# A change to a kernel

A Trainium2 kernel in raw Bass. Each change is traced through the code before it is run; then its result is given, and at the end why.

## The inputs

The reference program's inputs, by name, type and shape:

~~~text
L0_attn_x: float32 [8, 512, 512]
L0_attn_w_qkv: float32 [512, 1536]
L0_attn_w_o: float32 [512, 512]
L0_ffn_ln1_w: float32 [512]
L0_ffn_ln2_w: float32 [512]
L0_ffn_kv_d_w: float32 [512, 128]
L0_ffn_q_d_w: float32 [512, 128]
L0_ffn_k_u_w: float32 [128, 256]
L0_ffn_v_u_w: float32 [128, 512]
L0_ffn_q_u_w: float32 [128, 256]
L0_ffn_rope_k_w: float32 [512, 256]
L0_ffn_rope_q_w: float32 [128, 256]
L0_ffn_o_w: float32 [512, 512]
L0_ffn_sh_gate: float32 [512, 256]
L0_ffn_sh_up: float32 [512, 256]
L0_ffn_sh_down: float32 [256, 512]
L0_ffn_r_gate: float32 [7, 512, 256]
L0_ffn_r_up: float32 [7, 512, 256]
L0_ffn_r_down: float32 [7, 256, 512]
L0_ffn_router_w: float32 [512, 7]
L0_ffn_router_b: float32 [7]
~~~

## The kernel

This version passes the check below. Parts that the changes do not touch are left out, as marked.

~~~python
# ... lines 1 to 3 stand in the diff
from concourse import mybir
F32 = mybir.dt.float32
F32R = mybir.dt.float32r
BF16 = mybir.dt.bfloat16
U32 = mybir.dt.uint32
ALU = mybir.AluOpType
ACT = mybir.ActivationFunctionType
P = 128
D = 512
CT = D // P
T = 512
TT = T // P
NH = 16
HD = D // NH
GH = P // HD
NG = NH // GH
RD = HD // 2
LAT = D // 4
FF = 256
FT = FF // P
NR = 7
# ... lines 25 to 30 left out
OUTS = NG + 1
# ... lines 32 to 35 left out
class Ring:
    def __init__(self, tensor, filled, freed, names):
        self.tensor, self.filled, self.freed = tensor, filled, freed
        self.n = len(freed)
        assert len(set(names)) == len(names)
        self.number = {name: k for k, name in enumerate(names)}
    def at(self, name):
        return self.number[name] % self.n
    def bank(self, name):
        return self.tensor[:, self.at(name), :]
    def full(self, name):
        return self.filled, self.number[name] + 1
    def empty(self, name):
        return self.freed[self.at(name)], self.number[name] // self.n
    def out(self, name):
        return self.freed[self.at(name)], self.number[name] // self.n + 1
    def release(self, name):
# ... lines 53 to 58 stand in the diff
    end_layer = core_of(f)[1] if ends else None
# ... lines 60 to 79 stand in the diff
    if g == 2:
        steps = []
# ... lines 82 to 164 stand in the diff
            yield step, *which
def attention_layers(nc, x, weights, tables, ln1_w, x1_out, xin_kept, h_out, x_slots, blocks):
    w_qkv, w_o, kv_d, q_d, k_u, v_u, q_u, rope_k, rope_q, o_w = weights
    cores = 2 * blocks
    order = list(attention_order(cores))
    with ExitStack() as ctx:
        def sb(name, shape, dt=F32):
            return ctx.enter_context(nc.sbuf_tensor(name, shape, dt))
# ... lines 173 to 177 left out
        wqkv = sb("wqkv", [P, CT, 3 * D])
        wo = sb("wo", [P, 2, CT, D])
        wlat = sb("wlat", [P, CT, 2, LAT])
        wku = sb("wku", [P, NH * RD])
        wvu = sb("wvu", [P, D])
        wq2 = sb("wq2", [P, NH, 2, RD])
        wkr = sb("wkr", [P, CT, NH * RD])
        rope1 = sb("rope1", [P, TT, 2, HD])
        rope2 = sb("rope2", [P, TT, 2, RD])
        ln1w = sb("ln1w", [P, CT])
        ident = sb("ident", [P, P])
        ones = sb("ones", [P, HD])
        minus_half = sb("minus_half", [P, TT])
# ... lines 191 to 198 stand in the diff
        parts = sb("parts", [P, 4, T], F32R)
        stacks = [sb(f"stacks{n}", [P, 2, GH, T], F32R) for n in range(STACKS)]
        probs = sb("probs", [P, 2, GH, T])
        outT = sb("outT", [P, OUTS, T])
        total = sb("total", [P, T])
        whole = sb("whole", [P, T])
# ... lines 205 to 216 left out
        middle = ring("middle", 2, list(middle_fills(order)))
# ... lines 218 to 238 left out
        xr_done = semaphore("xr_done")
# ... lines 240 to 244 left out
        plain_done = semaphore("plain_done")
        rotated = semaphore("rotated")
        high_done = semaphore("high_done")
# ... lines 248 to 260 left out
        out_done = semaphore("out_done")
        def number_in_layer(c):
            return core_of(c)[0]
        def second_before(n):
            return sum(core_of(m // NG)[1] for m in range(n))
        with nc.Block() as block:
            @block.sync
            def _(sp):
                in_rows = "o (t p) c -> p (o t) c"
                by_c = "(c p) n -> p c n"
                def load_weights():
# ... lines 272 to 282 left out
                    sp.dma_start(wkr[:, :, :], rope_k.rearrange(by_c, p=P)).then_inc(rest_in, 16)
                    sp.dma_start(wo[:, 1], o_w.rearrange(by_c, p=P)).then_inc(rest_in, 16)
                    sp.wait_ge(consts, N_CONSTS)
                def stack(n):
                    sp.wait_ge(high_done, 2 * (n + 1))
                    sp.wait_ge(*middle.out(("qT", n)))
                    sp.wait_ge(*middle.out(("kT", n)))
                    if n >= STACKS:
                        sp.wait_ge(st_filled, GH * TT * (n - STACKS + 1))
                    for h in range(GH):
                        for s, chosen in enumerate((slice(0, 2), slice(2, 0, -1), slice(0, 4, 3))):
                            sp.dma_start(stacks[n % STACKS][s * HD:(s + 1) * HD, :, h, :].bitcast(F32),
                                         parts[h * HD:(h + 1) * HD, chosen, :].bitcast(F32))\
                              .then_inc(stacked[n % STACKS][h], 16)
# ... lines 297 to 310 left out
                def repeat_inverses(n):
                    sp.wait_ge(gathered, 16 * GH * (n + 1))
                    if n > 0:
                        sp.wait_ge(out_done, n)
# ... lines 315 to 318 left out
                def rows_free(c):
                    f = c - 2
                    if f >= 0 and core_of(f)[1] == 0:
                        sp.wait_ge(xin_stored, 16 * (number_in_layer(f) + 1))
                    if f >= 0 and core_of(f)[1] == 1:
                        sp.wait_ge(h_stored, 16 * (number_in_layer(f) + 1))
                def load_rows(c):
                    s, a = core_of(c - 1)
# ... lines 327 to 329 left out
                    source = (x, xin_kept)[a]
                    sp.dma_start(rows[:, :, :], source[s:s + 1, :, :].rearrange(in_rows, p=P)).then_inc(rows_in, 16)
# ... lines 332 to 338 stand in the diff
                    sp.wait_ge(x1_done, TT * (s + 1))
                    sp.dma_start(x1_out[s:s + 1, :, :].rearrange(in_rows, p=P), rows[:, :, :]).then_inc(x1_stored, 16)
                def store_xin(f):
                    s = core_of(f)[0]
                    sp.wait_ge(xin_done, TT * (s + 1))
                    sp.dma_start(xin_kept[s:s + 1, :, :].rearrange(in_rows, p=P), rows[:, :, :])\
# ... lines 345 to 360 stand in the diff
                        gather_inverses(*which)
                    if step == "RI":
# ... lines 363 to 365 left out
                    if step == "XS":
# ... lines 367 to 369 left out
                    if step == "HS":
# ... lines 371 to 375 left out
            def _(pool):
                pool.memset(ones[:, :], 1.0).then_inc(consts, 1)
                pool.memset(minus_half[:, :], -0.5).then_inc(consts, 1)
                pool.memset(ident[:, :], 0.0).then_inc(consts_step, 1)
# ... lines 380 to 393 left out
                def y_root(f, t):
                    k = TT * core_of(f)[0] + t
                    pool.wait_ge(meanvar_done[1], k + 1)
                    pool.tensor_scalar(padded[:, 1, t, 0:1], meanvar[:, 1, t, 1:2], EPS, None, ALU.add)\
                        .then_inc(padded_done[1], 1)
                    pool.tensor_scalar(minus_mean[:, 0, t, :], meanvar[:, 1, t, 0:1], -1.0, None, ALU.mult)\
                        .then_inc(padded_done[1], 1)
                    pool.wait_ge(padded_done[1], 2 * (k + 1))
                    pool.tensor_tensor(rstd[:, 1, t, 0:1], padded[:, 1, t, 0:1], minus_half[:, 0:1], ALU.pow)\
                        .then_inc(rstd_done[1], 1)
                    pool.wait_ge(rstd_done[1], k + 1)
                    pool.tensor_tensor(shift[:, 0, t, 0:1], minus_mean[:, 0, t, :], rstd[:, 1, t, 0:1], ALU.mult)\
                        .then_inc(shift_done[0], 1)
                def x1_roots(f, t):
# ... lines 408 to 411 left out
                    pool.tensor_scalar(padded[:, 2, t, 1:2], meanvar[:, 2, t, 1:2], 1.0 + EPS, EPS * EPS,
                                       ALU.mult, ALU.add).then_inc(padded_done[2], 1)
# ... lines 414 to 421 left out
                def add_rotated(n, which):
                    a = core_of(n // NG)[1]
                    pool.wait_ge(cos_done, 2 * n + which + 1)
                    pool.wait_ge(*middle.out((("q", "k")[which], n)))
                    mine = qk[:, n % NG, which, :, :]
                    if a == 0:
                        mine = mine.rearrange("p t d -> p (t d)")
                        pool.tensor_tensor(mine, mine, turned[:, which, :], ALU.add).then_inc(rotated, 1)
                    else:
                        mine = mine.rearrange("p t (h s d) -> p (t h) s d", h=GH, s=2)[:, :, 1, :]
                        sin_part = turned[:, which, 0:T // 2].rearrange("p (t d) -> p t d", d=RD)
                        pool.tensor_tensor(mine, mine, sin_part, ALU.add).then_inc(rotated, 1)
# ... lines 434 to 437 left out
                                       base=0, pattern=[[0, GH], [1, P]], channel_multiplier=-1)\
                        .then_inc(causal, 1)
# ... lines 440 to 457 stand in the diff
                        close(*which)
            @block.scalar
            def _(act):
# ... lines 461 to 473 stand in the diff
                        act.wait_ge(negmax_in[n % 2], 16 * (n // 2))
                    act.wait_ge(*score.full(name))
                    act.activation(negmax[:, n % 2, :], score.bank(name)[0:GH * TT, 0:P], ACT.Copy,
                                   scale=-1.0).then_inc(score.release(name), 1)
# ... lines 478 to 482 left out
                def exps(n, j, h):
# ... lines 484 to 487 left out
                    first, width = (P, P) if j == TT - 1 else (0, T - P * j)
                    act.wait_ge(st_filled, u + 1)
                    act.activation(probs[:, m % 2, h, 0:width], scoresT[:, u % ST_BANKS, first:first + width],
                                   ACT.Exp, scale=SCALE).then_inc(exp_done, 1)
                def take_output(n):
                    if n > 0:
                        act.wait_ge(sums_spread, 16 * GH * n)
                        act.wait_ge(out_done, n)
                    act.wait_ge(pv_done, TT * (n + 1))
                    act.activation(total[:, :], sum_ps[:, :], ACT.Copy)
                    act.activation(whole[:, :], out_ps[:, :], ACT.Copy).then_inc(taken, 1)
                def norm_y(f, t):
                    act.wait_ge(shift_done[0], TT * core_of(f)[0] + t + 1)
                    act.activation(normed[:, t, :], normed[:, t, :], ACT.Identity,
                                   bias=shift[:, 0, t, 0:1], scale=rstd[:, 1, t, 0:1]).then_inc(y_normed, 1)
                def rms_rows(f, t):
                    act.wait_ge(shift_done[1], TT * core_of(f)[0] + t + 1)
                    act.activation(normed[:, t, :], rows[:, t, :], ACT.Identity,
                                   bias=shift[:, 1, t, 1:2], scale=rstd[:, 2, t, 1:2]).then_inc(xr_done, 1)
                def norm_rows(f, t):
                    if t == 0:
                        act.wait_ge(x1_stored, 16 * (core_of(f)[0] + 1))
                    act.activation(rows[:, t, :], rows[:, t, :], ACT.Identity,
                                   bias=shift[:, 1, t, 0:1], scale=rstd[:, 2, t, 0:1]).then_inc(xin_done, 1)
                def clear(k):
                    CLEAR = T - 2 * P
                    act.dma_start(x_slots[k:k + 1, :, :].rearrange("k p (j c) -> p (k j) c", c=CLEAR),
                                  mask[:, 0:CLEAR].unsqueeze(1).to_broadcast([P, TT * D // CLEAR, CLEAR]))\
# ... lines 516 to 518 left out
                for step, *which in order:
                    if step == "T":
                        take_high(*which)
                    if step == "O":
                        take_output(*which)
                        if which[0] < NR * blocks:
                            clear(*which)
                    if step == "ST":
# ... lines 527 to 542 stand in the diff
                        rms_rows(*which)
                    if step == "XI":
# ... lines 545 to 553 stand in the diff
                for n in range(STACKS):
                    dve.memset(stacks[n][ROWMAX:ROWMAX + 1, 1, :, :].bitcast(F32), 1.0).then_inc(consts, 1)
# ... lines 556 to 560 left out
                def first_stats(p, t):
                    s = core_of(p)[0]
                    dve.wait_ge(normed_in, 16 * (s + 1))
                    take_stats(0, s, t, normed[:, t, :])
                def first_norm(p, t):
                    dve.wait_ge(rstd_done[0], core_of(p)[0] + 1)
                    dve.tensor_scalar(normed[:, t, :], normed[:, t, :], meanvar[:, 0, t, 0:1], rstd[:, 0, t, 0:1],
                                      ALU.subtract, ALU.mult).then_inc(first_normed, 1)
                def rotate(n, which):
                    a = core_of(n // NG)[1]
                    r = 2 * n + which
                    name = ("q", "k")[which], n
                    dve.wait_ge(*middle.full(name))
                    if r >= 2:
                        dve.wait_ge(rotated, r - 1)
                    if n >= NG:
                        dve.wait_ge(*middle.full((("qT", "kT")[which], n - NG)))
                    to = qk[:, n % NG, which, :, :]
                    if a == 0:
                        from_rows = middle.bank(name).rearrange("p (t h d) -> p t h d", t=TT, h=GH)
                        cos_part = to.rearrange("p t (h d) -> p t h d", h=GH)
                    else:
                        split = "p (t h s d) -> p t h s d" if which == 0 else "p (t s h d) -> p t h s d"
                        halves = middle.bank(name).rearrange(split, t=TT, h=GH, s=2)
                        to = to.rearrange("p t (h s d) -> p t h s d", h=GH, s=2)
                        dve.tensor_copy(to[:, :, :, 0, :], halves[:, :, :, 0, :]).then_inc(plain_done, 1)
                        from_rows = halves[:, :, :, 1, :]
                        cos_part = to[:, :, :, 1, :]
                    width, table = ((HD, rope1), (RD, rope2))[a]
                    sin_part = turned[:, which, 0:TT * GH * width].rearrange("p (t h d) -> p t h d", t=TT, h=GH)
                    cos, sin = (table[:, :, s, :].unsqueeze(2).to_broadcast([P, TT, GH, width]) for s in range(2))
                    dve.tensor_tensor(cos_part, from_rows, cos, ALU.mult).then_inc(cos_done, 1)
                    first, second = slice(0, width // 2), slice(width // 2, width)
                    dve.tensor_tensor(sin_part[:, :, :, first], from_rows[:, :, :, second], sin[:, :, :, first],
# ... lines 595 to 605 stand in the diff
                    if h == 0 and part == 0 and n >= 2:
                        dve.wait_ge(*score.full(("M", n - 2)))
                    dve.wait_ge(*score.full(name))
                    for t in ((0, 1), (2,), (3,))[part]:
                        if before[0] >= 0:
                            if t == 0:
                                dve.wait_ge(max_done, GH * n + h)
                            else:
                                dve.wait_ge(*score.out(("S", *before, part)))
                        first = P * 2 * (t == 1)
                        width = P * (t + 1)
                        ins = dve.tensor_tensor_reduce(
                            unused[:, t, 0:width], score.bank(name)[:, first:first + width],
                            mask[:, T - width:T], 1.0, MASKED, ALU.add, ALU.max,
                            rowmax[:, n % 2, TT * h + t:TT * h + t + 1])
                        if t == 0:
                            ins.then_inc(max_done, 1)
                        else:
                            ins.then_inc(score.release(name), 1)
                def invert(n):
                    dve.wait_ge(sums_spread, 16 * GH * (n + 1))
                    if n > 0:
                        dve.wait_ge(gathered, 16 * GH * n)
# ... lines 629 to 639 stand in the diff
                    dve.wait_ge(rows_in, 16 * (f + 1))
                    dve.wait_ge(y_normed, TT * k + t + 1)
                    dve.tensor_tensor(rows[:, t, :], normed[:, t, :], rows[:, t, :], ALU.add).then_inc(x1_done, 1)
                    dve.wait_ge(x1_done, TT * k + t + 1)
                    take_stats(2, k, t, rows[:, t, :])
                dve.wait_ge(rest_in, 16 * N_REST)
                for step, *which in order:
                    if step == "LS":
# ... lines 648 to 675 stand in the diff
                        pe.wait_ge(first_normed, TT * (s + 1))
                    if k == 0 and a == 1:
                        pe.wait_ge(xr_done, TT * (s + 1))
                    for t in range(TT):
# ... lines 680 to 732 stand in the diff
                    if part == 0:
                        pe.wait_ge(stacked[n % STACKS][h], PER_STACK * (n // STACKS + 1))
                    pe.wait_ge(*score.empty(name))
                    for t in ((0, 1), (2,), (3,))[part]:
                        width = max(2 * P, P * (t + 1))
                        first = 2 * P * (t == 1)
                        ins = pe.matmul(score.bank(name)[:, first:first + width],
                                        heads[0:ROWMAX, 0, h, t * P:(t + 1) * P],
                                        heads[0:ROWMAX, 1, h, 0:width], start=True, stop=True)
                    ins.then_inc(score.filled, 1)
                def transpose_max(n):
                    name = "M", n
                    pe.wait_ge(*score.empty(name))
                    pe.wait_ge(max_done, GH * (n + 1))
                    for part in range(3):
                        pe.wait_ge(*score.out(("S", n, GH - 1, part)))
                    pe.transpose(score.bank(name)[0:GH * TT, 0:P], rowmax[:, n % 2, :], ident[:, :])\
                      .then_inc(score.filled, 1)
                def scores_less_max(n, j, h):
# ... lines 752 to 754 left out
                    first = min(P * j, T - 2 * P)
# ... lines 756 to 758 left out
                    pe.matmul(scoresT[:, u % ST_BANKS, 0:T - first], heads[0:ROWMAX + 1, 1, h, j * P:(j + 1) * P],
                              heads[0:ROWMAX + 1, 0, h, first:T], start=True, stop=True).then_inc(st_filled, 1)
                def times_v(n, j):
                    c, g = divmod(n, NG)
                    m = TT * n + j
# ... lines 764 to 770 stand in the diff
                            head = (GH * g + h) * HD
                            left = ones[:, :] if is_sum else v[:, c % 2, j, head:head + HD]
                            ins = pe.matmul(to[h * HD:(h + 1) * HD, P * j:T], left,
# ... lines 774 to 785 stand in the diff
                for step, *which in order:
                    if step == "XT":
                        columns(*which)
                    if step == "LAT":
                        latents(*which)
                    if step == "P":
                        project(*which)
                    if step == "T":
                        transpose_group(*which)
                    if step == "V":
                        values(*which)
                    if step == "S":
                        scores(*which)
# ... lines 799 to 806 left out
TOP = 2
REGION = 8
XR = 4
XB = 3
def expert_layer(nc, h_in, x1_in, ln2_w, weights, kept, out, blocks):
# ... lines 812 to 816 left out
    with ExitStack() as ctx:
        def sb(name, shape, dt=F32):
            return ctx.enter_context(nc.sbuf_tensor(name, shape, dt))
# ... lines 820 to 829 left out
        ident = sb("ident2", [P, P])
# ... lines 831 to 852 left out
        share = sb("share", [P, blocks, TT, TOP])
# ... lines 854 to 858 left out
        mine = sb("mine", [P, TOP, TT, NR])
        slotf = sb("slotf", [P, TOP, TT])
        slot = sb("slot", [P, blocks, TOP, TT], U32)
        steps = sb("steps", [P, REGION])
# ... lines 863 to 868 left out
        passed = sb("passed", [P, routed, NR - 1])
        behind = sb("behind", [P, routed, NR - 1])
        expert = sb("expert", [P, routed])
        before = sb("before", [P, routed])
# ... lines 873 to 929 left out
        xr_done = semaphore("xr_done2")
# ... lines 931 to 953 left out
        rows = "o (t p) c -> p (o t) c"
        flat_slots = [k.rearrange("k p (j c) -> (k p j) c", c=D) for k in (x_slots, y_slots)]
        with nc.Block() as block:
            @block.sync
            def _(sp):
# ... lines 959 to 1049 left out
            def _(pool):
# ... lines 1051 to 1125 left out
            def _(act):
# ... lines 1127 to 1130 left out
                def normed(s):
                    act.wait_ge(rms_done, s + 1)
                    for t in range(TT):
                        act.activation(xr[:, s % XR, t, :], xr[:, s % XR, t, :], ACT.Copy,
                                       scale=rms[:, s % 2, t:t + 1]).then_inc(xr_done, 1)
# ... lines 1136 to 1216 left out
            def _(dve):
# ... lines 1218 to 1481 left out
            def _(pe):
                def product(to, pairs, first=True, last=True):
                    for n, (left, right) in enumerate(pairs):
                        ins = pe.matmul(to, left, right, start=(first and n == 0), stop=(last and n == len(pairs) - 1))
                    return ins
# ... lines 1487 to 1489 left out
                def transposed_rows(o, c):
# ... lines 1491 to 1496 left out
                    for t in range(TT):
                        ins = pe.transpose(opening.bank(name)[:, t * P:(t + 1) * P], xr[:, o % XR, t, c * P:(c + 1) * P],
                                           ident[:, :])
                    ins.then_inc(opening.filled, 1)
                def logits(s):
# ... lines 1502 to 1506 left out
                    pairs = []
# ... lines 1508 to 1510 left out
                def logits_by_token(s):
# ... lines 1512 to 1514 left out
                    for t in range(TT):
                        ins = pe.transpose(opening.bank(name)[:, t * P:(t + 1) * P], zT[:, t * P:(t + 1) * P], ident[:, :])
                    ins.then_inc(opening.filled, 1)
                def rank(s):
                    name = "rank", s
                    to = opening.bank(name)
# ... lines 1521 to 1524 left out
                    for t in range(TT):
                        for later in range(t + 1, TT + 1):
                            ins = pe.matmul(to[:, later * NR:(later + 1) * NR], ones[:, :], either[:, t, :],
# ... lines 1528 to 1600 left out
    for to, of in (("gates", "gate"), ("ups", "up"), ("downs", "down")):
# ... lines 1602 to 1616 left out
~~~

## The check

Each version is built for the chip and then run in the instruction-level simulator with its race detector on. The run must end, and the outputs must be finite and agree with the reference within bounds. A version can fail by a data race, a semaphore race, a deadlock, NaN or inf, wrong values, a read of memory that it has not written, or a refusal by the build. The simulator fills memory that was never written with NaN and refuses most reads of bytes that still belong to an earlier tile. The race detector takes semaphore waits and drains, with what follows from them, as order. Queue order serves between TensorE's matmuls and transposes, except in the row-tile case below; on another engine it does not order a compute instruction's write after an earlier compute instruction's read, whatever the distance. It also counts as data races, when nothing orders them, two engines on one PSUM bank and 32-partition quadrant, reads included; two matmuls from different row tiles of one tiling mode into one bank and quadrant; and two Pool instructions in which different Q7 cores both read or both write the same 16 partitions, the cores being counted from each operand's start partition. A wait on an engine's compute instruction covers its earlier compute instructions. Most reads of SBUF or PSUM bytes last written under another tensor's name are refused, padding included.

## Change 1, to the kernel above

~~~diff
--- before.py
+++ after.py
@@ -1,3 +1,4 @@
+import collections
 from contextlib import ExitStack
 import numpy as np
 import concourse.bass as bass
@@ -53,6 +54,8 @@
         return self.freed[self.at(name)]
 def core_of(c):
     return 2 * (c // 4) + c % 2, c % 4 // 2
+def quarters(*step):
+    return [(*step, k) for k in range(4)]
 def projections_between(c, g, cores):
     f, p = c - 1, c + 1
     ends, starts = f >= 0, p < cores
@@ -60,20 +63,23 @@
     start_layer = core_of(p)[1] if starts else None
     n = NG * c
     if g == 0:
-        steps = [("P", n + 2, 0), ("P", n + 2, 1)]
+        steps = quarters("P", n + 2, 0) + quarters("P", n + 2, 1)
         if starts and start_layer == 0:
             steps += [("LS", p, 0), ("LS", p, 1)]
         if ends:
-            steps += [("Y", f, 0), ("Y", f, 1)]
+            steps += quarters("Y", f, 0) + quarters("Y", f, 1)
         return steps
     if g == 1:
-        steps = [("P", n + 3, 0), ("P", n + 3, 1)]
+        steps = quarters("P", n + 3, 0)
+        k1 = quarters("P", n + 3, 1)
         if ends and end_layer == 0:
-            steps += [("YN", f, 0), ("Y", f, 2), ("YN", f, 1), ("X1", f, 0), ("Y", f, 3), ("YN", f, 2), ("X1", f, 1),
-                      ("XR", f, 0), ("YN", f, 3), ("X1", f, 2), ("XR", f, 1), ("X1", f, 3), ("XS", f), ("XR", f, 2),
-                      ("XR", f, 3)]
+            steps += [("YN", f, 0), *quarters("Y", f, 2), ("YN", f, 1), ("X1", f, 0), *quarters("Y", f, 3),
+                      ("YN", f, 2), ("X1", f, 1), k1[0], ("XR", f, 0), ("YN", f, 3), ("X1", f, 2), k1[1],
+                      ("XR", f, 1), ("X1", f, 3), ("XS", f), k1[2], ("XR", f, 2), k1[3], ("XR", f, 3)]
+        else:
+            steps += k1
         if ends and end_layer == 1:
-            steps += [("Y", f, 2), ("Y", f, 3), ("HS", f)]
+            steps += quarters("Y", f, 2) + quarters("Y", f, 3) + [("HS", f)]
         if starts and start_layer == 0:
             steps += [("LS", p, 2), ("LS", p, 3), ("LR", p), *(("LN", p, t) for t in range(TT))]
         return steps
@@ -82,83 +88,92 @@
         if starts:
             steps += [("XT", p, k) for k in range(CT)]
         if starts and start_layer == 1:
-            steps += [("LAT", p, 0), ("LAT", p, 1)]
+            steps += quarters("LAT", p, 0) + quarters("LAT", p, 1)
         if ends and end_layer == 0:
             steps += [("XI", f, t) for t in range(TT)] + [("IS", f)]
         if starts:
-            steps += [("P", n + 4, 0), ("P", n + 4, 1)]
+            steps += quarters("P", n + 4, 0) + quarters("P", n + 4, 1)
         if starts and start_layer == 0:
-            steps += [("V", p, 0), ("V", p, 1)]
+            steps += quarters("V", p, 0) + quarters("V", p, 1)
         return steps
     steps = [("XL", c + 1)]
     if p + 1 < cores and core_of(p + 1)[1] == 0:
         steps += [("NL", p + 1)]
     if starts:
-        steps += [("P", n + 5, 0), ("P", n + 5, 1)]
-        steps += [("V", p, t) for t in range(2 * (1 - start_layer), TT)]
+        steps += quarters("P", n + 5, 0) + quarters("P", n + 5, 1)
+        for t in range(2 * (1 - start_layer), TT):
+            steps += quarters("V", p, t)
     return steps
+def columns_of(step, *which):
+    if step == "P":
+        a, keys = core_of(which[0] // NG)[1], which[1]
+        return (4 * CT * P, (4 * P, 4 * (CT + 1) * P // 2)[keys])[a]
+    if step == "V":
+        return 4 * T if core_of(which[0])[1] == 0 else T
+    if step in ("Y", "LAT"):
+        return 4 * T
+    if step == "XT":
+        return 2 * T
+    if step == "T":
+        return 2 * T
+    if step == "S":
+        return (4 * P, 3 * P, 4 * P)[which[2]]
+    if step == "ST":
+        return T - min(P * which[1], T - 2 * P)
+    if step == "PV":
+        return 8 * (T - P * which[1])
+    return 0
+def merged(core, between):
+    whole = sum(columns_of(*step) for step in between) + sum(columns_of(*step) for _, step in core)
+    passed, between = 0, collections.deque(between)
+    for share, step in core:
+        while between and passed < share * whole:
+            passed += columns_of(*between[0])
+            yield between.popleft()
+        passed += columns_of(*step)
+        yield step
+    yield from between
+def head_group(n, groups):
+    more = n + 1 < groups
+    steps = []
+    if n > 0:
+        steps += [(0.0, ("O", n - 1)), (0.30, ("I", n - 1)), (0.32, ("GI", n - 1)), (0.48, ("RI", n - 1)),
+                  (0.50, ("CL", n - 1))]
+    if more:
+        steps += [(0.0, ("T", n + 1, 0)), (0.02, ("T", n + 1, 1)), (0.95, ("M", n + 1))]
+        steps += [(0.22 + 0.058 * (3 * h + part), ("S", n + 1, h, part)) for h in range(GH) for part in range(3)]
+    for j, (first, apart) in enumerate(((0.07, 0.03), (0.22, 0.04), (0.43, 0.03), (0.62, 0.03))):
+        steps += [(first + apart * h, ("ST", n, j, h)) for h in range(GH)]
+    steps += [(share, ("PV", n, j)) for j, share in enumerate((0.38, 0.57, 0.76, 0.955))]
+    return sorted(steps, key=lambda step: step[0])
 def attention_order(cores):
     yield from [("NL", 0), *(("LS", 0, t) for t in range(TT)), ("LR", 0), *(("LN", 0, t) for t in range(TT)),
-                *(("XT", 0, k) for k in range(CT)), ("P", 0, 0), ("P", 0, 1), ("NL", 1), ("P", 1, 0), ("T", 0),
-                ("V", 0, 0), ("V", 0, 1), ("P", 1, 1)]
+                *(("XT", 0, k) for k in range(CT)), *quarters("P", 0, 0), *quarters("P", 0, 1), ("NL", 1),
+                *quarters("P", 1, 0), ("T", 0, 0), ("T", 0, 1), *quarters("V", 0, 0), *quarters("V", 0, 1),
+                *quarters("P", 1, 1)]
     for h in range(GH):
         yield from [("S", 0, h, part) for part in range(3)]
         if h in (0, 2):
-            yield "V", 0, 2 + h // 2
+            yield from quarters("V", 0, 2 + h // 2)
     yield "M", 0
     groups = NG * cores
     for n in range(groups):
-        more = n + 1 < groups
-        between = projections_between(n // NG, n % NG, cores)
-        GAPS = 7
-        gaps = [[step for k, step in enumerate(between) if k * GAPS // len(between) == gap] for gap in range(GAPS)]
-        def scores(h, part):
-            return [("S", n + 1, h, part)] if more else []
-        def transposed(j, first, last):
-            return [("ST", n, j, h) for h in range(first, last)]
-        if n > 0:
-            yield "O", n - 1
-        if more:
-            yield "T", n + 1
-        yield from gaps[0]
-        yield from transposed(0, 0, 4)
-        yield from gaps[1]
-        yield from scores(0, 0) + transposed(1, 0, 2) + scores(0, 1) + transposed(1, 2, 4) + scores(0, 2)
-        if n > 0:
-            yield from [("I", n - 1), ("GI", n - 1)]
-        yield from gaps[2]
-        yield "PV", n, 0
-        yield from scores(1, 0) + transposed(2, 0, 2) + scores(1, 1)
-        if n > 0:
-            yield from [("RI", n - 1), ("CL", n - 1)]
-        yield from transposed(2, 2, 4) + scores(1, 2)
-        yield from gaps[3]
-        yield "PV", n, 1
-        yield from scores(2, 0) + transposed(3, 0, 2) + scores(2, 1) + transposed(3, 2, 4) + scores(2, 2)
-        yield from gaps[4]
-        yield from scores(3, 0) + scores(3, 1)
-        yield "PV", n, 2
-        yield from scores(3, 2) + gaps[5]
-        if more:
-            yield "M", n + 1
-        yield "PV", n, 3
-        yield from gaps[6]
+        yield from merged(head_group(n, groups), projections_between(n // NG, n % NG, cores))
     f, n = cores - 1, groups - 1
-    yield from [("O", n), ("I", n), ("GI", n), ("RI", n), ("CL", n), *(("Y", f, t) for t in range(TT)), ("HS", f)]
+    yield from [("O", n), ("I", n), ("GI", n), ("RI", n), ("CL", n)]
+    for t in range(TT):
+        yield from quarters("Y", f, t)
+    yield "HS", f
 def middle_fills(order):
     for step, *which in order:
-        if step == "P":
+        if step == "T":
+            yield ("qT", "kT")[which[1]], which[0]
+        if step == "P" and which[2] == 0:
             yield ("q", "k")[which[1]], which[0]
-        if step == "T":
-            yield from [("qT", *which), ("kT", *which)]
-        if step == "V":
-            yield "v", *which
-        if step == "Y":
-            yield "y", *which
+        if step in ("V", "Y", "LAT") and which[2] == 0:
+            yield step, *which[:2]
         if step == "XT":
-            yield "xT", *which
-        if step == "LAT":
-            yield "lat", *which
+            yield step, *which
 def score_fills(order):
     for step, *which in order:
         if step in ("S", "M"):
@@ -191,8 +206,8 @@
         mask = sb("mask", [P, T])
         rows = sb("rows", [P, TT, D])
         normed = sb("normed", [P, TT, D])
-        xT = sb("xT", [P, CT, T])
-        v = sb("v", [P, 2, TT, D])
+        xT = sb("XT", [P, CT, T])
+        v = sb("V", [P, 2, TT, D])
         latT = sb("latT", [P, 2, T])
         qk = sb("qk", [P, NG, 2, TT, P])
         turned = sb("turned", [P, 2, T])
@@ -332,7 +347,7 @@
                 def load_normed(p):
                     s = core_of(p)[0]
                     if p > 0:
-                        sp.wait_ge(*middle.full(("xT", p - 1, CT - 1)))
+                        sp.wait_ge(*middle.full(("XT", p - 1, CT - 1)))
                     sp.dma_start(normed[:, :, :], x[s:s + 1, :, :].rearrange(in_rows, p=P)).then_inc(normed_in, 16)
                 def store_x1(f):
                     s = core_of(f)[0]
@@ -345,16 +360,16 @@
                       .then_inc(xin_stored, 16)
                 def store_h(f):
                     s = core_of(f)[0]
-                    sp.wait_ge(*middle.out(("y", f, TT - 2)))
-                    sp.wait_ge(*middle.out(("y", f, TT - 1)))
+                    sp.wait_ge(*middle.out(("Y", f, TT - 2)))
+                    sp.wait_ge(*middle.out(("Y", f, TT - 1)))
                     sp.dma_start(h_out[s:s + 1, :, :].rearrange(in_rows, p=P), rows[:, :, :]).then_inc(h_stored, 16)
                 for step, *which in order:
                     if step == "NL":
                         load_normed(*which)
                         if which[0] == 0:
                             load_weights()
-                    if step == "T":
-                        stack(*which)
+                    if step == "T" and which[1] == 1:
+                        stack(which[0])
                     if step == "O":
                         spread_sums(*which)
                     if step == "GI":
@@ -440,18 +455,18 @@
                 def close(n):
                     pool.wait_ge(repeated, 16 * GH * (n + 1))
                     if n >= OUTS:
-                        pool.wait_ge(*middle.full(("y", (n - OUTS) // NG, TT - 1)))
+                        pool.wait_ge(*middle.full(("Y", (n - OUTS) // NG, TT - 1)))
                     pool.tensor_tensor(outT[:, n % OUTS, :], whole[:, :], inverse[:, :], ALU.mult).then_inc(out_done, 1)
                 pool.wait_ge(consts, N_CONSTS)
                 for step, *which in order:
-                    if step == "P":
-                        add_rotated(*which)
+                    if step == "P" and which[2] == 3:
+                        add_rotated(*which[:2])
                     if step == "ST" and which[2] == GH - 1:
                         cut(TT * which[0] + which[1])
                     if step == "LR":
                         first_roots(*which)
-                    if step == "Y" and core_of(which[0])[1] == 0:
-                        y_root(*which)
+                    if step == "Y" and which[2] == 3 and core_of(which[0])[1] == 0:
+                        y_root(*which[:2])
                     if step == "X1":
                         x1_roots(*which)
                     if step == "CL":
@@ -461,13 +476,13 @@
                 def copy(name, to, scale=1.0):
                     act.wait_ge(*middle.full(name))
                     act.activation(to, middle.bank(name), ACT.Copy, scale=scale).then_inc(middle.release(name), 1)
-                def take_high(n):
-                    if n > 0:
+                def take_high(n, which):
+                    if n > 0 and which == 0:
                         for h in range(GH):
                             act.wait_ge(stacked[(n - 1) % STACKS][h], PER_STACK * ((n - 1) // STACKS + 1))
-                    for which, name in enumerate(("qT", "kT")):
-                        act.wait_ge(*middle.full((name, n)))
-                        act.activation(parts[:, which, :], middle.bank((name, n)), ACT.Copy).then_inc(high_done, 1)
+                    name = ("qT", "kT")[which], n
+                    act.wait_ge(*middle.full(name))
+                    act.activation(parts[:, which, :], middle.bank(name), ACT.Copy).then_inc(high_done, 1)
                 def take_negmax(n):
                     name = "M", n
                     if n >= 2:
@@ -527,16 +542,16 @@
                         exps(*which)
                     if step == "M":
                         take_negmax(*which)
-                    if step == "V":
-                        c, t = which
+                    if step == "V" and which[2] == 3:
+                        c, t, _ = which
                         if c >= 2 and t == 0:
                             act.wait_ge(pv_done, TT * NG * (c - 1))
-                        copy(("v", c, t), v[:, c % 2, t, :])
-                    if step == "Y" and core_of(which[0])[1] == 0:
-                        f, t = which
+                        copy(("V", c, t), v[:, c % 2, t, :])
+                    if step == "Y" and which[2] == 3 and core_of(which[0])[1] == 0:
+                        f, t, _ = which
                         if t == 0:
-                            act.wait_ge(*middle.full(("xT", f + 1, CT - 1)))
-                        copy(("y", f, t), normed[:, t, :])
+                            act.wait_ge(*middle.full(("XT", f + 1, CT - 1)))
+                        copy(("Y", f, t), normed[:, t, :])
                     if step == "YN":
                         norm_y(*which)
                     if step == "XR":
@@ -545,9 +560,10 @@
                         norm_rows(*which)
                     if step == "XT":
                         p, k = which
-                        copy(("xT", p, k), xT[:, k, :], scale=ln1w[:, k:k + 1] if core_of(p)[1] == 1 else 1.0)
-                    if step == "LAT":
-                        copy(("lat", *which), latT[:, which[1], :])
+                        copy(("XT", p, k), xT[:, k, :], scale=ln1w[:, k:k + 1] if core_of(p)[1] == 1 else 1.0)
+                    if step == "LAT" and which[2] == 3:
+                        p, m, _ = which
+                        copy(("LAT", p, m), latT[:, m, :])
                 act.wait_ge(cleared, 16 * NR * blocks)
             @block.vector
             def _(dve):
@@ -595,11 +611,11 @@
                                       ALU.mult)
                     dve.tensor_tensor(sin_part[:, :, :, second], from_rows[:, :, :, first], sin[:, :, :, second],
                                       ALU.mult).then_inc(middle.release(name), 1)
-                def take_low(n):
-                    for which, name in enumerate(("qT", "kT")):
-                        dve.wait_ge(high_done, 2 * n + which + 1)
-                        dve.tensor_tensor(parts[:, 2 + which, :], middle.bank((name, n)), parts[:, which, :],
-                                          ALU.subtract).then_inc(middle.release((name, n)), 1)
+                def take_low(n, which):
+                    name = ("qT", "kT")[which], n
+                    dve.wait_ge(high_done, 2 * n + which + 1)
+                    dve.tensor_tensor(parts[:, 2 + which, :], middle.bank(name), parts[:, which, :], ALU.subtract)\
+                       .then_inc(middle.release(name), 1)
                 def maxima(n, h, part):
                     name = "S", n, h, part
                     before = divmod(GH * n + h - 1, GH)
@@ -629,11 +645,11 @@
                     dve.reciprocal(spread[:, 1, :], spread[:, 0, :]).then_inc(inverted, 1)
                 def add_y(f, t):
                     dve.wait_ge(rows_in, 16 * (f + 1))
-                    dve.wait_ge(*middle.full(("y", f, t)))
-                    dve.tensor_tensor(rows[:, t, :], middle.bank(("y", f, t)), rows[:, t, :], ALU.add)\
-                       .then_inc(middle.release(("y", f, t)), 1)
+                    dve.wait_ge(*middle.full(("Y", f, t)))
+                    dve.tensor_tensor(rows[:, t, :], middle.bank(("Y", f, t)), rows[:, t, :], ALU.add)\
+                       .then_inc(middle.release(("Y", f, t)), 1)
                 def y_stats(f, t):
-                    dve.wait_ge(*middle.out(("y", f, t)))
+                    dve.wait_ge(*middle.out(("Y", f, t)))
                     take_stats(1, core_of(f)[0], t, normed[:, t, :])
                 def x1_rows(f, t):
                     k = core_of(f)[0]
@@ -648,28 +664,24 @@
                         first_stats(*which)
                     if step == "LN":
                         first_norm(*which)
-                    if step == "P":
-                        rotate(*which)
+                    if step == "P" and which[2] == 3:
+                        rotate(*which[:2])
                     if step == "T":
                         take_low(*which)
                     if step == "S":
                         maxima(*which)
                     if step == "I":
                         invert(*which)
-                    if step == "Y":
-                        (y_stats, add_y)[core_of(which[0])[1]](*which)
+                    if step == "Y" and which[2] == 3:
+                        (y_stats, add_y)[core_of(which[0])[1]](*which[:2])
                     if step == "X1":
                         x1_rows(*which)
             @block.tensor
             def _(pe):
-                def product(to, pairs):
-                    for n, (left, right) in enumerate(pairs):
-                        ins = pe.matmul(to, left, right, start=(n == 0), stop=(n == len(pairs) - 1))
-                    return ins
                 def tile_of(rows_T, c, t):
                     return rows_T[:, c, t * P:(t + 1) * P]
                 def columns(p, k):
-                    name = "xT", p, k
+                    name = "XT", p, k
                     s, a = core_of(p)
                     pe.wait_ge(*middle.empty(name))
                     if k == 0 and a == 0:
@@ -680,53 +692,66 @@
                         ins = pe.transpose(tile_of(middle.tensor, middle.at(name), t), normed[:, t, k * P:(k + 1) * P],
                                            ident[:, :])
                     ins.then_inc(middle.filled, 1)
-                def latents(p, m):
-                    name = "lat", p, m
-                    if m == 0:
-                        pe.wait_ge(*middle.out(("xT", p, CT - 2)))
-                        pe.wait_ge(*middle.out(("xT", p, CT - 1)))
-                    pe.wait_ge(*middle.empty(name))
-                    product(middle.bank(name), [(wlat[:, c, m, :], xT[:, c, :]) for c in range(CT)])\
-                        .then_inc(middle.filled, 1)
-                def project(n, which):
+                def latents(p, m, c):
+                    name = "LAT", p, m
+                    if m == 0 and c == 0:
+                        pe.wait_ge(*middle.out(("XT", p, CT - 2)))
+                        pe.wait_ge(*middle.out(("XT", p, CT - 1)))
+                    if c == 0:
+                        pe.wait_ge(*middle.empty(name))
+                    ins = pe.matmul(middle.bank(name), wlat[:, c, m, :], xT[:, c, :], start=(c == 0), stop=(c == CT - 1))
+                    if c == CT - 1:
+                        ins.then_inc(middle.filled, 1)
+                def project(n, which, t):
                     a, g = core_of(n // NG)[1], n % NG
                     name = ("q", "k")[which], n
-                    if g == 0 and which == 0:
-                        for last in ([("xT", n // NG, k) for k in (CT - 2, CT - 1)],
-                                     [("lat", n // NG, m) for m in range(2)])[a]:
+                    if g == 0 and which == 0 and t == 0:
+                        for last in ([("XT", n // NG, k) for k in (CT - 2, CT - 1)],
+                                     [("LAT", n // NG, m) for m in range(2)])[a]:
                             pe.wait_ge(*middle.out(last))
+                    if t == 0:
+                        pe.wait_ge(*middle.empty(name))
+                    to = tile_of(middle.tensor, middle.at(name), t)
+                    if a == 0:
+                        first = which * D + g * P
+                        for c in range(CT):
+                            ins = pe.matmul(to, tile_of(xT, c, t), wqkv[:, c, first:first + P],
+                                            start=(c == 0), stop=(c == CT - 1))
+                    elif which == 0:
+                        ins = pe.matmul(to, tile_of(latT, 1, t),
+                                        wq2[:, g * GH:(g + 1) * GH, :, :].rearrange("p h s d -> p (h s d)"),
+                                        start=True, stop=True)
+                    else:
+                        mine = slice(g * GH * RD, (g + 1) * GH * RD)
+                        pe.matmul(to[:, 0:GH * RD], tile_of(latT, 0, t), wku[:, mine], start=True, stop=True)
+                        for c in range(CT):
+                            ins = pe.matmul(to[:, GH * RD:P], tile_of(xT, c, t), wkr[:, c, mine],
+                                            start=(c == 0), stop=(c == CT - 1))
+                    if t == TT - 1:
+                        ins.then_inc(middle.filled, 1)
+                def transpose_group(n, which):
+                    name = ("qT", "kT")[which], n
                     pe.wait_ge(*middle.empty(name))
+                    pe.wait_ge(rotated, 2 * n + which + 1)
+                    if core_of(n // NG)[1] == 1:
+                        pe.wait_ge(plain_done, 2 * second_before(n) + which + 1)
                     for t in range(TT):
-                        to = tile_of(middle.tensor, middle.at(name), t)
-                        if a == 0:
-                            first = which * D + g * P
-                            ins = product(to, [(tile_of(xT, c, t), wqkv[:, c, first:first + P]) for c in range(CT)])
-                        elif which == 0:
-                            ins = product(to, [(tile_of(latT, 1, t),
-                                                wq2[:, g * GH:(g + 1) * GH, :, :].rearrange("p h s d -> p (h s d)"))])
-                        else:
-                            mine = slice(g * GH * RD, (g + 1) * GH * RD)
-                            product(to[:, 0:GH * RD], [(tile_of(latT, 0, t), wku[:, mine])])
-                            ins = product(to[:, GH * RD:P], [(tile_of(xT, c, t), wkr[:, c, mine]) for c in range(CT)])
+                        ins = pe.transpose(tile_of(middle.tensor, middle.at(name), t), qk[:, n % NG, which, t, :],
+                                           ident[:, :])
                     ins.then_inc(middle.filled, 1)
-                def transpose_group(n):
-                    for which, name in enumerate(("qT", "kT")):
-                        pe.wait_ge(*middle.empty((name, n)))
-                        pe.wait_ge(rotated, 2 * n + which + 1)
-                        if core_of(n // NG)[1] == 1:
-                            pe.wait_ge(plain_done, 2 * second_before(n) + which + 1)
-                        for t in range(TT):
-                            ins = pe.transpose(tile_of(middle.tensor, middle.at((name, n)), t),
-                                               qk[:, n % NG, which, t, :], ident[:, :])
+                def values(p, t, c):
+                    name = "V", p, t
+                    if c == 0:
+                        pe.wait_ge(*middle.empty(name))
+                    if core_of(p)[1] == 0:
+                        ins = pe.matmul(middle.bank(name), tile_of(xT, c, t), wqkv[:, c, 2 * D:3 * D],
+                                        start=(c == 0), stop=(c == CT - 1))
+                    else:
+                        mine = slice(c * P, (c + 1) * P)
+                        ins = pe.matmul(middle.bank(name)[:, mine], tile_of(latT, 0, t), wvu[:, mine],
+                                        start=True, stop=True)
+                    if c == CT - 1:
                         ins.then_inc(middle.filled, 1)
-                def values(p, t):
-                    name = "v", p, t
-                    pe.wait_ge(*middle.empty(name))
-                    if core_of(p)[1] == 0:
-                        pairs = [(tile_of(xT, c, t), wqkv[:, c, 2 * D:3 * D]) for c in range(CT)]
-                    else:
-                        pairs = [(tile_of(latT, 0, t), wvu[:, :])]
-                    product(middle.bank(name), pairs).then_inc(middle.filled, 1)
                 def scores(n, h, part):
                     heads = stacks[n % STACKS]
                     name = "S", n, h, part
@@ -764,7 +789,7 @@
                     if j == 0 and n > 0:
                         pe.wait_ge(taken, n)
                     if g == 0:
-                        pe.wait_ge(*middle.out(("v", c, j)))
+                        pe.wait_ge(*middle.out(("V", c, j)))
                     pe.wait_ge(causal, m + 1)
                     for to, is_sum in ((out_ps, False), (sum_ps, True)):
                         for h in range(GH):
@@ -774,12 +799,15 @@
                                             probs[:, m % 2, h, 0:T - P * j],
                                             start=(j == 0), stop=(j == TT - 1))
                     ins.then_inc(pv_done, 1)
-                def output(f, t):
-                    name = "y", f, t
-                    pe.wait_ge(*middle.empty(name))
-                    pe.wait_ge(out_done, NG * (f + 1))
-                    product(middle.bank(name), [(tile_of(outT, (NG * f + c) % OUTS, t), wo[:, core_of(f)[1], c, :])
-                                                for c in range(CT)]).then_inc(middle.filled, 1)
+                def output(f, t, c):
+                    name = "Y", f, t
+                    if c == 0:
+                        pe.wait_ge(*middle.empty(name))
+                        pe.wait_ge(out_done, NG * (f + 1))
+                    ins = pe.matmul(middle.bank(name), tile_of(outT, (NG * f + c) % OUTS, t), wo[:, core_of(f)[1], c, :],
+                                    start=(c == 0), stop=(c == CT - 1))
+                    if c == CT - 1:
+                        ins.then_inc(middle.filled, 1)
                 pe.wait_ge(consts, N_CONSTS)
                 pe.wait_ge(qkv_in, 16)
                 pe.wait_ge(rest_in, 16 * N_REST)
~~~

### Trace

1. The diff, in order:
 - `collections` is imported and `quarters` added. Steps P, Y, V and LAT are now four steps each.
 - `projections_between` lists quarters.
 - `columns_of`, `merged` and `head_group` replace the seven gaps. T is split into `("T", n, 0)` and `("T", n, 1)`.
 - `middle_fills` numbers the two-bank `middle` ring at quarter 0. Names become "V", "Y", "XT", "LAT".
 - Buffers `xT` and `v` get new name strings only.
 - Sync: `stack` runs at T part 1. `store_h` and `load_normed` use the new names.
 - Pool: `add_rotated` and `y_root` run at quarter 3.
 - ACT: `take_high(n, which)`, with copies of V, Y and LAT at quarter 3.
 - DVE: `take_low(n, which)`, with `rotate` and the Y steps at quarter 3.
 - PE: each product is one matmul or one tile per step. `middle.empty` is awaited at quarter 0 and `middle.filled` rises at quarter 3.

2. Names. `sb("XT", ...)` and `sb("V", ...)` keep their shapes, and the Python variables stay `xT` and `v`. The printed ring lookups use "XT", "V", "Y" and "LAT", matching what `middle_fills` yields (`yield step, *which[:2]`). This closes.

3. Accumulation. Is splitting `product` harmful? `values` with a=0 writes bank `("V", p, t)` with start at c=0 and stop at c=3. Other PE work between quarters goes to other banks: `T` to the other middle slot, `ST` to `scoresT`, `S` and `M` to the `score` ring, `PV` to `out_ps` and `sum_ps`. The Trainium skill's PSUM page confines the clearing of written bits to the bank and quadrants being written, so an open group survives. The a=1 V quarters write disjoint columns with start each and accumulate nothing. This closes.

4. Ring numbering. `full(name)` is `self.filled, self.number[name] + 1`, one counter for all fills, and the number is taken at quarter 0. The question is whether another middle fill can fall between quarter 0 and quarter 3. In `merged` the candidates from the core list are the two T steps, at shares 0.0 and 0.02.

5. Column counts of the core steps, when n+1 exists:
 - T: 2·1024 = 2048.
 - S: 4·(512+384+512) = 5632.
 - ST: 4·(512+384+256+256) = 5632.
 - PV: 8·(512+384+256+128) = 10240.
 - Sum: 23552.

 T(n+1,0) is emitted with passed = 0, and passed becomes 1024. A between step comes ahead of T(n+1,1) when 1024 < 0.02·whole, so when whole > 51200.

6. First trips, core 0:
 - n=0: between holds 8 P quarters of 2048, 16384 in all. whole = 39936 and 0.02·whole = 798. T1 follows T0 directly.
 - n=1: the same total, since nothing ends and LS, LR and LN count 0. T1 follows T0 directly.
 - n=2: XT 4096, P 16384 and V 16384 give whole = 60416, threshold 1208. The visible list begins with the XT steps, and `("XT", 1, 0)` is a complete fill in one step, so nothing is left half done.

7. n=3 (c=0, g=3, p=1). `core_of(1)` is (1, 0), so start_layer = 0. Between is XL (0), perhaps NL (0: `core_of(2)[1]` is 1, so none), P(5,0) and P(5,1) at 2048 per quarter = 16384, and V(1,2) and V(1,3) = 16384. whole = 56320 and 0.02·whole = 1126.4. After T(4,0) passed is 1024 < 1126.4, so XL goes, then P(5,0,0), making 3072. Then T(4,1) goes, making 4096. The fill numbers are T(4,0) = k−1, P(5,0) = k, T(4,1) = k+1.

8. Meaning on the counter. T(4,1) raises `filled` only to k+1, because P(5,0) has not finished. `take_high(4, 1)` waits `middle.full(("kT", 4))`, which is k+2. That value needs the increment at `if t == TT - 1: ins.then_inc(middle.filled, 1)` in P(5,0,3). So ACT stands at T(4,1) until PE reaches P(5,0,3).

9. What PE meets first. Continuing `merged` with passed = 4096:
 - ST(3,0,0), share 0.07 → 3942: emitted at once, passed 4608.
 - ST(3,0,1), 0.10 → 5632: P(5,0,1) first (6656), then ST, 7168.
 - ST(3,0,2), 0.13 → 7322: P(5,0,2) first (9216), then ST, 9728.
 - ST(3,0,3), 0.16 → 9011: emitted at once, 10240.
 - ST(3,1,0), 0.22 → 12390: P(5,0,3) first.

 All four ST of j=0 therefore precede P(5,0,3) on PE.

10. Can PE issue four ST products without ACT? They go to `scoresT[:, u % ST_BANKS, ...]` and are freed by `exps` on ACT (`exp_done`), which stands after T(4,1) in the ACT order, since both engines walk the same `order`. The PE wait itself is in the omitted lines 756 to 758, and the value of ST_BANKS is left out too. The bank budget bounds ST_BANKS: of 8 banks, `middle` takes 2, `out_ps` and `sum_ps` one each, and the score ring at least 1. At most 3 remain. Even with 3, ST(3,0,3) reuses the bank of ST(3,0,0), whose exp is behind the blocked `take_high`.

11. The cycle: PE at ST(3,0,3) or earlier awaits exp_done from ACT. ACT at T(4,1) awaits filled ≥ k+2. That increment is in P(5,0,3), later on PE. The Trainium skill's PSUM page says the ACT queue is strict FIFO and matmuls start and complete in program order, so neither passes the other. Could the old version meet this? There T filled both banks in one step and each P was whole, so no fill was open across another.

12. Would a wrong early read come first? `rotate(5, 0)` waits only k+1, which T(4,1) supplies. On DVE, though, it follows `take_low(4, 1)`, which waits `high_done`, which follows filled ≥ k+2. So that read is ordered and cannot precede the stall. Nor does the stack for n=4 run ahead, since it needs `middle.out(("kT", 4))`.

13. Weighing: the open numbering of a half-done fill blocks ACT at n=3 on every schedule. Without the unseen exp wait the same spot would be an unordered overwrite of `scoresT`, but the passing code must protect that reuse. No value or space fault was found ahead of it. The forecast is a hang in group 3.

Verdict before the run: it deadlocks (chance of passing: 4 in 100).

### Result

The version deadlocked.

~~~text
DeadlockException: Deadlock detected!
simulate(): machine quiescent with 43 timeline(s) still parked — deadlock:
  core 0 I-13552: parked on SemWait { wait: SyncWait { sync_type: semaphore, id: 151, ant_name: Some("exp_done"), wait_mode: sem_ge_imm, wait_value: Some(49), wait_reg: None }, receive_overhead_ns: 29 }
  core 0 I-173: parked on SemWait { wait: SyncWait { sync_type: semaphore, id: 138, ant_name: Some("high_done"), wait_mode: sem_ge_imm, wait_value: Some(10), wait_reg: None }, receive_overhead_ns: 0 }
  core 0 I-2431: parked on SemWait { wait: SyncWait { sync_type: semaphore, id: 151, ant_name: Some("exp_done"), wait_mode: sem_ge_imm, wait_value: Some(52), wait_reg: None }, receive_overhead_ns: 35 }
[cut]
~~~

## Trying a fix

Steps 7 to 11 found this. high_done 10 is stack(4) awaiting take_high(4, 1). exp_done 49 is likely a PE bank reuse in ST(3,0), and 52 likely cut(12). The rest is cut. The patch makes T's halves adjacent. A like misplacement, Y(1,0,0) before CL(7), is mended too.

~~~diff
--- before.py
+++ after.py
@@ -126,11 +126,12 @@
 def merged(core, between):
     whole = sum(columns_of(*step) for step in between) + sum(columns_of(*step) for _, step in core)
-    passed, between = 0, collections.deque(between)
+    passed, between, closed = 0, collections.deque(between), False
     for share, step in core:
-        while between and passed < share * whole:
+        while between and passed < share * whole and (closed or between[0][0] != "Y" or between[0][2] != 0):
             passed += columns_of(*between[0])
             yield between.popleft()
         passed += columns_of(*step)
         yield step
+        closed = closed or step[0] == "CL"
     yield from between
 def head_group(n, groups):
@@ -141,5 +142,5 @@
                   (0.50, ("CL", n - 1))]
     if more:
-        steps += [(0.0, ("T", n + 1, 0)), (0.02, ("T", n + 1, 1)), (0.95, ("M", n + 1))]
+        steps += [(0.0, ("T", n + 1, 0)), (0.0, ("T", n + 1, 1)), (0.95, ("M", n + 1))]
         steps += [(0.22 + 0.058 * (3 * h + part), ("S", n + 1, h, part)) for h in range(GH) for part in range(3)]
     for j, (first, apart) in enumerate(((0.07, 0.03), (0.22, 0.04), (0.43, 0.03), (0.62, 0.03))):
~~~

Both T halves at 0.0 precede every quarter, so no fill opens inside another. In group 8, 5760 core plus 7168 P columns fall below 0.30 of 47104, so Y(1,0,0) would precede CL(7), while Pool's cut(33) likely needs a later ST. The guard holds Y until CL; only Y steps follow it in that list. Counts and space stay unchanged. An ordering in left-out lines remains the main risk. Chance of passing: 88 in 100.

The patched version passed the check.

The run confirms that the check passes with both edits; the patched version was not run on a chip. The T edit cures the fault shown and gives up the 0.02 gap, which let a projection quarter between the halves. No run tested the guard alone. It gives up early Y quarters, as in group 8; its need there rests on a guess at `cut`'s left-out wait. In a group with g == 1 it holds no step, since `between[0][2]` is the tile `t`, which is 2 or 3 there. The wait in `output` does not need a hold there: it asks for `NG * (f + 1)`, which the CL of the group before supplies. The bank reuse and `cut(12)` were guesses too.

## Why change 1 failed

`full` compares one shared counter with a number that `middle_fills` assigns at a fill's first step, so fills must finish in number order. The rule comes from the code. Before the change, each P was one step and one T step filled both banks, which protected that order. A chip would hang too: per the Trainium skill's PSUM page the ACT queue is strict FIFO and matmuls start and complete in program order.

The trace in hindsight. The forecast was right. Steps 7 to 11 decided it, and their sums and the order of the four ST steps hold. Step 10 rested on left-out lines for the exp wait and ST_BANKS, and bounded the banks at 3. The message supports such a wait but prints neither ST_BANKS nor the engines, so the exact ST at which PE stands remains unsettled. The trace stopped at group 3; the patched version also guards the placement of Y in later groups, where no run showed a fault.

To carry over. When a ring with one shared fill counter has a fill split over several scheduled steps, run the scheduler's arithmetic for each kind of group and check that no later-numbered fill raises the counter before an earlier-numbered one has finished.
